# A change to a kernel

A Trainium2 kernel in Tile. Each change is traced through the code before it is run; then its result is given, and at the end why.

## The inputs

The reference program's inputs, by name, type and shape:

~~~text
x: float32 [2, 1024, 256]
ctx_1024: float32 [2, 77, 256]
L0_attn_Wq: float32 [256, 1024]
L0_attn_Wk: float32 [256, 1024]
L0_attn_Wv: float32 [256, 1024]
L0_attn_Wo: float32 [1024, 256]
L0_attn_W_feat: float32 [64, 128]
L0_xattn_Wq: float32 [256, 256]
L0_xattn_Wk: float32 [256, 256]
L0_xattn_Wv: float32 [256, 256]
L0_xattn_lambda_q1: float32 [8]
L0_xattn_lambda_q2: float32 [8]
L0_xattn_lambda_k1: float32 [8]
L0_xattn_lambda_k2: float32 [8]
L0_ffn_gate_w: float32 [16, 256]
L0_ffn_e_bias: float32 [16]
L0_ffn_gate_proj: float32 [16, 128, 256]
L0_ffn_up_proj: float32 [16, 128, 256]
L0_ffn_down_proj: float32 [16, 256, 128]
L0_ffn_shared_gate_w: float32 [128, 256]
L0_ffn_shared_up_w: float32 [128, 256]
L0_ffn_shared_down_w: float32 [256, 128]
~~~

## The kernel

This version passes the check below. Parts that the changes do not touch are left out, as marked.

~~~python
import math
from contextlib import ExitStack
import concourse.bass as bass
import concourse.tile as tile
from concourse import mybir
from concourse.bass import ts
from concourse.masks import make_identity
from concourse._compat import with_exitstack
FP = mybir.dt.float32
FR = mybir.dt.float32r
BF = mybir.dt.bfloat16
HP = mybir.dt.float16
I32 = mybir.dt.int32
U32 = mybir.dt.uint32
AF = mybir.ActivationFunctionType
ALU = mybir.AluOpType
# ... lines 17 to 27 stand in the diff
QP = 2
EPS_DEN = 1e-6
NCTX = 77
XH, XHALF, XDH = 16, 8, 16
LAMBDA_INIT = 0.8
NSTK, SR, SH = 8, 32, 4
VCH = -(-XH // 2 * NCTX // P)
VLAST = XH // 2 * NCTX - (VCH - 1) * P
XU = 2
# ... lines 37 to 44 stand in the diff
NTAB = SH + VCH * VHD + P + 2 * TMAX
FMAX = 3.4028234663852886e38
def bc(ap, shape):
    return ap.to_broadcast(shape)
def halves(h):
    return slice(h * HD, (h + 1) * HD), slice((1 - h) * HD, (2 - h) * HD)
@with_exitstack
def decoder_layer(
    ctx: ExitStack,
    tc: tile.TileContext,
    x, xT, ctxT,
    a_wq, a_wk, a_wv, a_wo, a_wf,
    x_wqT, x_wkT, x_wvT, lq1, lq2, lk1, lk2,
    gate_wT, e_bias, guT, downT, sgT, suT, sdT,
    tables,
    out,
):
    nc = tc.nc
    PSUM = bass.MemoryType.PSUM
    const = ctx.enter_context(tc.tile_pool(name="const", bufs=1))
    psum = ctx.enter_context(tc.tile_pool(name="psum", bufs=2, space=PSUM))
# ... lines 66 to 79 stand in the diff
    nc.gpsimd.memset(causal, 1.0)
    nc.gpsimd.affine_select(
        out=causal, in_=causal, pattern=[[1, P]], compare_op=ALU.is_ge,
        fill=0.0, base=0, channel_multiplier=-1,
    )
    lnf = const.tile([P, 1], FP, name="lnf")
    nc.gpsimd.memset(lnf, -0.5 * math.log(NF))
    mhalf = const.tile([P, NT], FP, name="mhalf")
    nc.gpsimd.memset(mhalf, -0.5)
    before = const.tile([P, NE, NE], FP, name="before")
    nc.gpsimd.memset(before, 1.0)
    nc.gpsimd.affine_select(
        out=before, in_=before, pattern=[[1, NE], [-1, NE]], compare_op=ALU.is_gt,
        fill=0.0, base=0, channel_multiplier=0,
    )
    tab = const.tile([P, NTAB], FP, name="tab")
    nc.sync.dma_start(out=tab, in_=tables)
    own = tab[:, 0:SH]
    vown = tab[:, SH : SH + VCH * VHD].rearrange("p (c h) -> p c h", h=VHD)
    at = SH + VCH * VHD
# ... lines 100 to 111 left out
    bias = const.tile([P, NE], FP, name="bias")
# ... lines 113 to 127 left out
    def layernorm(xb, n, who):
        mv = stats.tile([P, n, 2], FP, tag=f"mv{who}", name="mv")
        for t in range(n):
            st = stats.tile([P, 6], FP, tag=f"st{who}", name="st")
            nc.vector.bn_stats(st, xb[:, t, :])
            nc.vector.bn_aggr(mv[:, t, :], st)
        ve = stats.tile([P, n], FP, tag=f"ve{who}", name="ve")
        nc.vector.tensor_scalar(ve, mv[:, :, 1], LN_EPS, None, ALU.add)
        rstd = stats.tile([P, n], FP, tag=f"rstd{who}", name="rstd")
        nc.gpsimd.tensor_tensor(rstd, ve, mhalf[:, 0:n], ALU.pow)
        shift = stats.tile([P, n], FP, tag=f"shift{who}", name="shift")
        nc.vector.scalar_tensor_tensor(
            shift, mv[:, :, 0], -1.0, rstd, ALU.mult, ALU.mult
        )
        for t in range(n):
            nc.scalar.activation(
                xb[:, t, :], xb[:, t, :], AF.Identity,
                scale=rstd[:, t : t + 1], bias=shift[:, t : t + 1],
            )
    stats = ctx.enter_context(tc.tile_pool(name="st", bufs=2))
    w2 = ctx.enter_context(tc.tile_pool(name="w2", bufs=1))
    pb = ctx.enter_context(tc.tile_pool(name="pb", bufs=2))
    dram = ctx.enter_context(
        tc.tile_pool(name="dram", bufs=1, space=bass.MemoryType.DRAM)
    )
    p1 = ExitStack()
# ... lines 154 to 159 stand in the diff
    wf = []
    for h in range(2):
        mine, other = halves(h)
        w = w1.tile([P, NF], FP, name=f"wf{h}")
# ... lines 164 to 197 stand in the diff
                mm3(pv[:, cc, :], [
                    ((xTb[0][:, kc, ts(c, P)], xTb[1][:, kc, ts(c, P)]),
                     (wvh[0][:, kc, :], wvh[1][:, kc, :])) for kc in range(KC)
                ])
            nc.scalar.copy(
# ... lines 203 to 260 stand in the diff
                    else:
                        nc.vector.tensor_tensor(Sn, pS, S, ALU.add)
                    state[pr] = Sn
                for h in range(2):
                    nc.tensor.matmul(
                        pn[:, cc, h, :], ats[h][:, c, :], vx[:, c, 2 * hp + h, :],
                        start=True, stop=(S is None),
                    )
                    if S is not None:
                        nc.tensor.matmul(
                            pn[:, cc, h, :], qps[h][:, ts(c, P)], S[:, h, :],
                            start=False, stop=True,
                        )
            den = stats.tile([P, 2, 2], FP, tag="den", name="den")
            nc.vector.tensor_scalar(den, pn[:, :, :, HD], EPS_DEN, None, ALU.add)
            rec = stats.tile([P, 2, 2], FP, tag="rec", name="rec")
            nc.vector.reciprocal(rec, den)
            nc.vector.tensor_tensor(
                y[:, ts(c2, 2), :].rearrange("p c (h d) -> p c h d", h=2),
                pn[:, :, :, 0:HD],
                bc(rec.unsqueeze(3), [P, 2, 2, HD]),
# ... lines 282 to 300 stand in the diff
                mm3(po[:, tt, :], [
                    ((yTh[:, hp, ts(t, P)], yTl[:, hp, ts(t, P)]),
                     (woh[0][:, hp, :], woh[1][:, hp, :]))
                    for hp in range(QP)
                ])
            nc.vector.tensor_tensor(
# ... lines 307 to 313 stand in the diff
        def first_part(i, pr):
            if pr == 0:
                made["x"] = load_xT(i)
                load_x(i)
            wqk = [
                load_w(w, ALL, ts(pr, P), [P, KC, P], f"w{nm}", f"w{nm}{pr}", 2)
# ... lines 320 to 360 stand in the diff
    def load2(src, n, name):
        t = w2.tile([P, KC, n], FP, name=name)
        nc.sync.dma_start(out=t, in_=src.rearrange("(kc p) n -> p kc n", p=P))
        return t
    def cross_weights():
        xwq = w2.tile([P, KC, D], FP, name="xwq")
        nc.sync.dma_start(out=xwq, in_=x_wqT.rearrange("(kc p) n -> p kc n", p=P))
        lprod = w2.tile([P, 2, XHALF], FP, name="lprod")
        nc.vector.tensor_tensor(lprod, lam4[:, 0:2, :], lam4[:, 2:4, :], ALU.mult)
        lsum = w2.tile([P, 2], FP, name="lsum")
        nc.vector.tensor_reduce(lsum, lprod, AX.X, ALU.add)
        lexp = w2.tile([P, 2], FP, name="lexp")
        nc.scalar.activation(lexp, lsum, AF.Exp)
        nlam = w2.tile([P, 1], FP, name="nlam")
        nc.vector.tensor_scalar(
            nlam, lexp[:, 1:2], lexp[:, 0:1], LAMBDA_INIT, ALU.subtract, ALU.subtract
        )
        return xwq, nlam
    def context(b):
        cT = pb.tile([P, KC, NCTX], FP, tag="cT", name="cT", bufs=1)
# ... lines 381 to 386 stand in the diff
            for kc in range(KC):
                nc.tensor.matmul(
# ... lines 389 to 394 stand in the diff
        nc.sync.dma_start(
            out=kdr.rearrange("s g p n -> p (s g) n"),
            in_=kq.rearrange("p s g n -> p (s g) n"),
        )
        kst = pb.tile([P, NSTK, NCTX], FP, tag="e", name="kst")
        for j in range(4):
            nc.sync.dma_start(
                out=kst[ts(j, SR), :, :],
                in_=kdr[j % 2].rearrange("g (m r) n -> r (g m) n", r=SR),
            )
        kd = w2.tile([P, NSTK, SH, NCTX], FR, tag="kd", name=f"kd{b}")
        for s in range(NSTK):
            nc.gpsimd.tensor_tensor(
                kd[:, s], bc(kst[:, s, :].unsqueeze(1), [P, SH, NCTX]),
                bc(own.unsqueeze(2), [P, SH, NCTX]), ALU.mult,
# ... lines 410 to 413 left out
        for kc in range(KC):
# ... lines 415 to 417 left out
        vc = pb.tile([NCTX, D], FP, tag="t2", name="vc")
# ... lines 419 to 433 left out
            out=vf[0:VLAST, :, VCH - 1, :], in_=vdr[:, n:, :].rearrange("g p d -> p g d")
        )
        vbd = w2.tile([P, 2, VCH, VHD, XDH], FP, tag="vbd", name=f"vbd{b}")
        for g in range(2):
            for p, c in ((P, slice(0, VCH - 1)), (VLAST, slice(VCH - 1, VCH))):
                nn = c.stop - c.start
                nc.vector.tensor_tensor(
                    vbd[0:p, g, c],
                    bc(vf[0:p, g, c, :].unsqueeze(2), [p, nn, VHD, XDH]),
# ... lines 443 to 449 stand in the diff
        for kc in range(KC):
            for t in range(XU):
                nc.tensor.transpose(pt[:, kc, t, :], xb[:, t, ts(kc, P)], ident)
        nc.scalar.copy(xT_, pt.rearrange("p k t n -> p k (t n)"))
        return xT_
    def mm(out, terms):
# ... lines 456 to 468 stand in the diff
        nc.sync.dma_start(
            out=qdr.rearrange("s g p n -> p (s g) n"),
            in_=qx.rearrange("p s g n -> p (s g) n"),
        )
        qst = pb.tile([P, NSTK, n], FR, tag="qst", name="qst", bufs=2)
        for j in range(4):
            nc.gpsimd.dma_start(
                out=qst[ts(j, SR), :, :],
# ... lines 477 to 499 stand in the diff
        c = stats.tile([P, XH // 2], FP, tag="xc", name="xc")
        nc.vector.scalar_tensor_tensor(
            c, r2[:, :, 1], nlam, den.rearrange("p (h s) -> p h s", s=2)[:, :, 0],
            ALU.mult, ALU.mult,
        )
        e2 = e.rearrange("p (h s) n -> p h s n", s=2)
        d = pb.tile([P, XH // 2, NCTX], FP, tag="d", name="d")
        n = XH // 4
        for h in range(n):
            nc.vector.scalar_tensor_tensor(
                d[:, h, :], e2[:, h, 1, :], c[:, h : h + 1], e2[:, h, 0, :],
                ALU.mult, ALU.add,
            )
        nc.gpsimd.tensor_tensor(
            d[:, n:], e2[:, n:, 1, :], bc(c[:, n:].unsqueeze(2), [P, XH // 2 - n, NCTX]),
            ALU.mult,
        )
        nc.gpsimd.tensor_tensor(d[:, n:], d[:, n:], e2[:, n:, 0, :], ALU.add)
        return d.rearrange("p h n -> p (h n)"), r2[:, :, 0]
    def cross_out(i, t, g, d, r, vbd):
        parts = []
        for c0, c1 in ((0, 4), (4, VCH)):
            pd = ps([P, 4, P], "pd")
            dT = pb.tile([P, 4, P], FP, tag="t2", name="dT")
            rows = P if c1 < VCH else VLAST
# ... lines 525 to 530 left out
        po = ps([P, XH // 2 * XDH], "pxo")
        for c, rows, dTc in parts:
# ... lines 533 to 544 left out
        xb = xs[i][:, t, ts(g, XH // 2 * XDH)]
        nc.vector.tensor_tensor(xb, o.rearrange("p h d -> p (h d)"), xb, ALU.add)
    def moe_weights(pool):
# ... lines 548 to 550 left out
        for kc in range(KC):
            nc.sync.dma_start(out=sh[:, kc, 0:INTER], in_=sgT[ts(kc, P), :])
            nc.sync.dma_start(out=sh[:, kc, INTER:D], in_=suT[ts(kc, P), :])
        nc.sync.dma_start(out=sh[:, KC, :], in_=sdT)
        return gw, sh
    def rank(val, n, tag):
        other = bc(val.unsqueeze(2), [P, XU, n, n])
        mine = bc(val.unsqueeze(3), [P, XU, n, n])
        eq = pb.tile([P, XU, n, n], FP, tag="t2", name="eq")
        gt = pb.tile([P, XU, n, n], FP, tag="t2", name="gt")
        nc.vector.tensor_tensor(eq, other, mine, ALU.is_equal)
        nc.vector.tensor_tensor(
            eq, eq, bc(before[:, 0:n, 0:n].unsqueeze(1), [P, XU, n, n]), ALU.mult
        )
        nc.vector.tensor_tensor(gt, other, mine, ALU.is_gt)
        nc.vector.tensor_tensor(gt, gt, eq, ALU.add)
        rk = stats.tile([P, XU, n], FP, tag=tag, name=tag)
        nc.vector.tensor_reduce(rk, gt, AX.X, ALU.add)
# ... lines 569 to 575 stand in the diff
            nc.sync.dma_start(
                out=batch["x2"][ts(at // XU, XU * P), :].rearrange("(t p) d -> p t d", p=P),
                in_=xb,
            )
            x2 = transposed(xb, "x2")
            pl = ps([P, XU, NE], "pl")
            for t in range(XU):
                mm(pl[:, t, :], [(x2[:, kc, ts(t, P)], gw[:, kc, :]) for kc in range(KC)])
            made["x2"], made["pl"] = x2, pl
        def ranks():
            pl = made["pl"]
            sc = stats.tile([P, XU, NE], FP, tag="sc", name="sc")
            nc.scalar.activation(sc, pl, AF.Exp, scale=-1.0)
            nc.vector.tensor_scalar(sc, sc, 1.0, None, ALU.add)
            nc.vector.reciprocal(sc, sc)
            v = stats.tile([P, XU, NE], FP, tag="v", name="v")
            nc.vector.tensor_tensor(v, sc, bc(bias.unsqueeze(1), [P, XU, NE]), ALU.add)
            NTG = XU * NG
            vp = v.rearrange("p t (g a b) -> p (t g) a b", g=NG, b=2)
            mm = stats.tile([P, NTG, 2, 2], FP, tag="mm", name="mm")
# ... lines 596 to 631 left out
        def shared_expert():
            x2 = made["x2"]
            n = XU * P
            pg = ps([P, 2, n], "pgs")
            for g in range(2):
                mm(pg[:, g, :], [(shared[:, kc, ts(g, P)], x2[:, kc, :])
                                 for kc in range(KC)])
            hid = gated(pg[:, 0, :], pg[:, 1, :], pb, "s", [P, n])
            po = ps([P, XU, D], "pso")
            for t in range(XU):
                mm(po[:, t, :], [(hid[:, ts(t, P)], shared[:, KC, :])])
            nc.vector.scalar_tensor_tensor(xb, po, 0.5, xb, ALU.mult, ALU.add)
        return [logits, shared_expert, ranks]
    def gated(g, u, pool, tag, shape, bufs=1):
        th = pool.tile(shape, FP, tag=f"{tag}th", name=f"{tag}th", bufs=bufs)
        nc.scalar.activation(th, g, AF.Tanh, scale=0.5)
        nc.vector.scalar_tensor_tensor(th, th, 1.0, g, ALU.add, ALU.mult)
# ... lines 649 to 658 stand in the diff
            "rank": pb.tile([P, n, NE], FP, tag=f"brank{b}", name="brank", bufs=1),
            "sel": pb.tile([P, n, NE], BF, tag=f"bsel{b}", name="bsel", bufs=1),
        }
    def dispatch(batch):
        sel, erk = batch["sel"], batch["rank"]
        n, slots = batch["n"], batch["slots"]
        pc = ps([P, n + 1, NE], "pc")
        nc.tensor.matmul(
# ... lines 667 to 678 left out
        cmp = pb.tile([P, NE, n], FP, tag="t2", name="dcmp")
# ... lines 680 to 683 left out
        nt = stats.tile([P, NE], FP, tag="nt", name="nt")
        nc.vector.tensor_reduce(nt, cmp, AX.X, ALU.add)
        bf = pb.tile([P, NE, NE], FP, tag="t2", name="dbf")
        nc.vector.tensor_tensor(
            bf, before, bc(nt.unsqueeze(1), [P, NE, NE]), ALU.mult
        )
        t0 = stats.tile([P, NE], FP, tag="t0", name="t0")
        nc.vector.tensor_reduce(t0, bf, AX.X, ALU.add)
        t1 = stats.tile([P, NE], FP, tag="t1", name="t1")
        nc.vector.tensor_tensor(t1, t0, nt, ALU.add)
        ec = pb.tile([1, slots, NE], FP, tag="e", name="dec")
        nc.vector.tensor_tensor(
            ec, bc(t1[0:1].unsqueeze(1), [1, slots, NE]),
            bc(col[0:1, 0:slots].unsqueeze(2), [1, slots, NE]), ALU.is_le,
        )
        ef = stats.tile([1, slots], FP, tag="ef", name="ef")
# ... lines 700 to 706 stand in the diff
        nc.vector.tensor_scalar(t0, t0, float(P), None, ALU.mult)
        nc.vector.tensor_tensor(
            pos, pc[:, 0:n, :], bc(t0.unsqueeze(1), [P, n, NE]), ALU.add
        )
        oh = pb.tile([P, n, NE], FP, tag="doh", name="doh", bufs=1)
        pw = pb.tile([P, n, NE], FP, tag="dpw", name="dpw", bufs=1)
        slot = pb.tile([P, TOP_K, n], FP, tag="dslot", name="dslot", bufs=1)
        wk = pb.tile([P, TOP_K, n], FP, tag="dwk", name="dwk")
        for k in range(TOP_K):
            nc.vector.tensor_scalar(oh, erk, float(k), None, ALU.is_equal)
            for src, dst in ((pos, slot), (batch["w"], wk)):
                nc.vector.tensor_tensor(pw, oh, src, ALU.mult)
                nc.vector.tensor_reduce(dst[:, k, :], pw, AX.X, ALU.add)
        batch["wk"] = wk
        si = pb.tile([P, TOP_K, n], I32, tag="dsi", name="dsi")
# ... lines 722 to 731 left out
        pt = ps([P, slots], "ptok")
        for k in range(TOP_K):
            for t0_ in range(0, n, NT):
# ... lines 735 to 740 left out
                om = pb.tile([P, NT, slots], HP, tag="dom", name="dom")
                nc.vector.tensor_tensor(
                    om, bc(col[:, 0:slots].unsqueeze(1), [P, NT, slots]),
                    bc(sf[:, k, tt].unsqueeze(2), [P, NT, slots]), ALU.is_equal,
                )
                nc.gpsimd.tensor_tensor(
                    om, om, bc(tok[:, tt].unsqueeze(2), [P, NT, slots]), ALU.mult
                )
                for t in range(NT):
                    nc.tensor.matmul(
                        pt, oj[:, t, :], om[:, t, :],
                        start=(k + t0_ + t == 0),
                        stop=(k == TOP_K - 1 and t0_ + t == n - 1),
                    )
        ti = pb.tile([P, slots], I32, tag="dti", name="dti")
        nc.vector.tensor_copy(ti, pt)
# ... lines 757 to 765 stand in the diff
                nc.gpsimd.indirect_dma_start(
                    out=yk, out_offset=None, in_=batch["y"],
                    in_offset=bass.IndirectOffsetOnAxis(
                        ap=batch["slot"].bitcast(U32)[:, k, t : t + 1], axis=0
                    ),
                )
                nc.vector.scalar_tensor_tensor(
                    xb[:, 0, :], yk, batch["wk"][:, k, t : t + 1], xb[:, 0, :],
# ... lines 774 to 792 stand in the diff
            lag = 1
            for n in range(20):
                for j, u in enumerate(unit):
                    if n >= j * lag and next(u, None) is not None:
                        yield
        def stages(u):
            weigh(u, 0)
            yield True
            for n in range(1, 1 + 2 * XU):
                weigh(u, n)
                if len(waiting[u]) > 1:
                    waiting[u].pop(0)()
                yield True
            waiting[u].pop(0)()
            yield True
# ... lines 808 to 817 stand in the diff
                nc.gpsimd.indirect_dma_start(
                    out=xg[:, j, :], out_offset=None, in_=batch["x2"],
                    in_offset=bass.IndirectOffsetOnAxis(
                        ap=batch["token"].bitcast(U32)[:, 2 * s + j : 2 * s + j + 1],
                        axis=0,
                    ),
                )
            xgs[s] = xg
        def turn(s):
            xg = xgs.pop(s)
            px = ps([P, 2, KC, P], "pxg")
            for j in range(2):
                for kc in range(KC):
# ... lines 831 to 870 stand in the diff
                out=batch["y"][ts(s, 2 * P), :].rearrange("(j p) d -> p j d", p=P), in_=y
# ... lines 872 to 885 stand in the diff
            dispatch(groups[b])
            moe.append(experts(groups[b]))
            moe.append(combine(groups[b]))
            yield
    def step(work, due):
        while due >= 1 and work:
            if next(work[0], work) is work:
                work.pop(0)
            else:
                due -= 1
        return due if work else 0.0
    made, moe, side = {}, [], []
    main = attention()
    due = 0.0
    for i in range(NBLK):
        if i == 1:
            xwq, nlam = cross_weights()
            gw, shared = moe_weights(w2)
            groups = [new_group(b) for b in range(len(GROUPS))]
# ... lines 905 to 924 stand in the diff
_LAM = [f"L0_xattn_lambda_{s}" for s in ("q1", "q2", "k1", "k2")]
def kernel(**inputs):
    import numpy as np
    import concourse.bacc as bacc
    from concourse.bass_utils import run_bass_kernel_spmd
    a = {k: np.asarray(v) for k, v in inputs.items()}
    x = a["x"].reshape(B * T, D)
    args = {"x": x, "xT": x.T, "ctxT": a["ctx_1024"].transpose(0, 2, 1)}
    for n in _ATTN:
        args[n] = a[n]
    for n in ("Wq", "Wk", "Wv"):
        args[f"L0_xattn_{n}T"] = a[f"L0_xattn_{n}"].T
    for n in _LAM:
        args[n] = a[n].reshape(1, XHALF)
    args["gate_wT"] = a["L0_ffn_gate_w"].T
# ... lines 940 to 958 left out
    for name, v in args.items():
        v = np.ascontiguousarray(v)
        arrays[f"in_{name}"] = v
        aps.append(
            nc.dram_tensor(
# ... lines 964 to 966 left out
    aps.append(nc.dram_tensor("out_0", (B * T, D), FP, kind="ExternalOutput").ap())
# ... lines 968 to 971 left out
~~~

## The check

Each version is built for the chip and then run in the instruction-level simulator with its race detector on. The run must end, and the outputs must be finite and agree with the reference within bounds. A version can fail by a data race, a semaphore race, a deadlock, NaN or inf, wrong values, a read of memory that it has not written, or a refusal by the build. The simulator fills memory that was never written with NaN and refuses most reads of bytes that still belong to an earlier tile. Tile gives a tile its slot at its first write; tiles of one tag take their slots in the order in which the code first writes them, while other ready work may be reordered; a deadlock over slots is found when the kernel is built. The race detector takes semaphore waits and drains, with what follows from them, as order. Queue order serves between TensorE's matmuls and transposes, except in the row-tile case below; on another engine it does not order a compute instruction's write after an earlier compute instruction's read, whatever the distance. It also counts as data races, when nothing orders them, two engines on one PSUM bank and 32-partition quadrant, reads included; two matmuls from different row tiles of one tiling mode into one bank and quadrant; and two Pool instructions in which different Q7 cores both read or both write the same 16 partitions, the cores being counted from each operand's start partition. A wait on an engine's compute instruction covers its earlier compute instructions. Most reads of SBUF or PSUM bytes last written under another tensor's name are refused, padding included.

## Change 1, to the kernel above

~~~diff
--- before.py
+++ after.py
@@ -17,11 +17,10 @@
 AX = mybir.AxisListType
 P = 128
 B, T, D = 2, 1024, 256
-ROW = T // P
-SIZES = (4, 4, 4, 2, 2)
-STARTS = [sum(SIZES[:i]) for i in range(len(SIZES))]
-NBLK = len(SIZES)
-NT = max(SIZES)
+BLK = 512
+NBLK = B * T // BLK
+BPB = T // BLK
+NT = BLK // P
 KC = D // P
 H, HD, NF = 16, 64, 128
 NPAIR = H // 2
@@ -37,8 +36,8 @@
 VHD = 3
 NE, INTER = 16, 128
 TOP_K = 4
-GROUPS = ((0, 3), (3, 5))
-TMAX = max(sum(SIZES[a:b]) for a, b in GROUPS)
+GROUPS = ((0, 3), (3, 4))
+TMAX = max((b - a) * NT for a, b in GROUPS)
 NG, EPG = 4, 4
 TOPK_GROUP, SCALING = 2, 2.5
 LN_EPS = 1e-5
@@ -66,14 +65,14 @@
     BANKS = {"pj": 2, "nm": 2, "x": 4}
     PS = {
         "pj": "pv ppq ppk pfqp pfkpT pat pk pxg py",
-        "nm": "pn pS pyT po pgu",
+        "nm": "pn pS pyT po pgu pht",
         "x": "s pkx pvx pt pq pd pxo pl pgs pso pc ptok",
     }
     PS = {n: tag for tag, names in PS.items() for n in names.split()}
     def ps(shape, name):
         tag = PS[name]
         return psum.tile(shape, FP, tag=tag, name=name, bufs=BANKS[tag])
-    xs = [const.tile([P, n, D], FP, name=f"xs{i}") for i, n in enumerate(SIZES)]
+    xs = [const.tile([P, NT, D], FP, name=f"xs{i}") for i in range(NBLK)]
     ident = const.tile([P, P], FP, name="ident")
     make_identity(nc, ident)
     causal = const.tile([P, P], FP, name="causal")
@@ -154,6 +153,8 @@
     w1 = p1.enter_context(tc.tile_pool(name="w1", bufs=1))
     pa = p1.enter_context(tc.tile_pool(name="pa", bufs=2))
     ph = p1.enter_context(tc.tile_pool(name="ph", bufs=3))
+    p2 = ExitStack()
+    pw = p2.enter_context(tc.tile_pool(name="pw", bufs=2))
     wf_raw = w1.tile([P, NF], FP, name="wf_raw")
     nc.sync.dma_start(out=wf_raw[0:HD, :], in_=a_wf)
     nc.sync.dma_start(out=wf_raw[HD:P, :], in_=a_wf)
@@ -164,34 +165,32 @@
         nc.vector.tensor_copy(w[mine, :], wf_raw[mine, :])
         nc.gpsimd.memset(w[other, :], -0.5)
         wf.append(w)
-    def tokens(i):
-        return slice(STARTS[i] * P, (STARTS[i] + SIZES[i]) * P)
     def load_xT(i):
-        n = SIZES[i] * P
-        h = pa.tile([P, KC, n], FR, tag="xTh", name=f"xTh{i}", bufs=1)
-        l = pa.tile([P, KC, n], FR, tag="xTl", name=f"xTl{i}", bufs=1)
+        h = pw.tile([P, KC, BLK], FR, tag="xTh", name=f"xTh{i}", bufs=1)
+        l = pw.tile([P, KC, BLK], FR, tag="xTl", name=f"xTl{i}", bufs=1)
         for kc in range(KC):
-            raw = pa.tile([P, n], FP, tag="raw", name=f"xraw{i}", bufs=2)
-            nc.sync.dma_start(out=raw, in_=xT[ts(kc, P), tokens(i)])
+            raw = pw.tile([P, BLK], FP, tag="raw", name=f"xraw{i}", bufs=2)
+            nc.sync.dma_start(out=raw, in_=xT[ts(kc, P), ts(i, BLK)])
             split(h[:, kc, :], l[:, kc, :], raw)
         return h, l
     def load_x(i):
         nc.sync.dma_start(
-            out=xs[i], in_=x[tokens(i), :].rearrange("(t p) d -> p t d", p=P)
+            out=xs[i], in_=x[ts(i, BLK), :].rearrange("(t p) d -> p t d", p=P)
         )
     def load_w(src, rows, cols, shape, tag, name, bufs):
-        raw = pa.tile(shape, FP, tag="raw", name=f"{name}r", bufs=2)
+        raw = pw.tile(shape, FP, tag="raw", name=f"{name}r", bufs=2)
         nc.sync.dma_start(
             out=raw, in_=src[rows, cols].rearrange("(c p) n -> p c n", p=P)
         )
-        h = pa.tile(shape, FR, tag=f"{tag}h", name=f"{name}h", bufs=bufs)
-        l = pa.tile(shape, FR, tag=f"{tag}l", name=f"{name}l", bufs=bufs)
+        pool = pa if tag == "wo" else pw
+        h = pool.tile(shape, FR, tag=f"{tag}h", name=f"{name}h", bufs=bufs)
+        l = pool.tile(shape, FR, tag=f"{tag}l", name=f"{name}l", bufs=bufs)
         split(h, l, raw)
         return h, l
-    def values(xTb, wvh, nt):
-        vx = pa.tile([P, nt, 2 * QP, HD + 1], FP, tag="vx", name="vx")
+    def values(xTb, wvh):
+        vx = pa.tile([P, NT, 2 * QP, HD + 1], FP, tag="vx", name="vx")
         nc.gpsimd.memset(vx[:, :, :, HD : HD + 1], 1.0)
-        for c2 in range(nt // 2):
+        for c2 in range(NT // 2):
             pv = ps([P, 2, 2 * QP * HD], "pv")
             for cc in range(2):
                 c = 2 * c2 + cc
@@ -203,58 +202,58 @@
                 vx[:, ts(c2, 2), :, 0:HD], pv.rearrange("p c (h d) -> p c h d", d=HD)
             )
         return vx
-    def stacks(xTb, w, nm, n):
-        pp = ps([P, n], f"pp{nm}")
+    def stacks(xTb, w, nm):
+        pp = ps([P, BLK], f"pp{nm}")
         mm3(pp, [((w[0][:, kc, :], w[1][:, kc, :]),
                   (xTb[0][:, kc, :], xTb[1][:, kc, :])) for kc in range(KC)])
         out = []
         for h in range(2):
             mine, other = halves(h)
-            s = pa.tile([P, n], FP, tag="st", name=f"{nm}s{h}", bufs=6)
+            s = pa.tile([P, BLK], FP, tag="st", name=f"{nm}s{h}", bufs=6)
             nc.scalar.copy(s[mine, :], pp[mine, :])
             nc.scalar.activation(s[other, :], pp[mine, :], AF.Square)
             out.append(s)
         return out
-    def feature(s, h, nm, n):
-        pf = ps([P, n], f"pf{nm}")
+    def feature(s, h, nm):
+        pf = ps([P, BLK], f"pf{nm}")
         nc.tensor.matmul(pf, wf[h], s, start=True, stop=True)
-        f = ph.tile([P, n], FP, tag=nm, name=nm, bufs=4 if nm == "qp" else 2)
+        f = ph.tile([P, BLK], FP, tag=nm, name=nm, bufs=4 if nm == "qp" else 2)
         nc.scalar.activation(f, pf, AF.Exp, bias=lnf)
         return f
-    def inside(qp, kpT, last, nt):
-        pat = ps([P, nt, P], "pat")
-        for c in range(nt):
+    def inside(qp, kpT, last):
+        pat = ps([P, NT, P], "pat")
+        for c in range(NT):
             nc.tensor.matmul(
                 pat[:, c, :], kpT[:, ts(c, P)], qp[:, ts(c, P)], start=True, stop=True
             )
-        at = ph.tile([P, nt, P], FP, tag="at", name="at", bufs=2)
+        at = ph.tile([P, NT, P], FP, tag="at", name="at", bufs=2)
         nc.vector.scalar_tensor_tensor(
-            at, pat, FMAX, bc(causal.unsqueeze(1), [P, nt, P]), ALU.min, ALU.mult
-        )
-        n = nt - 1 if last else nt
-        pk = ps([P, nt, NF], "pk")
+            at, pat, FMAX, bc(causal.unsqueeze(1), [P, NT, P]), ALU.min, ALU.mult
+        )
+        n = NT - 1 if last else NT
+        pk = ps([P, NT, NF], "pk")
         for c in range(n):
             nc.tensor.transpose(pk[:, c, :], kpT[:, ts(c, P)], ident)
-        kp = ph.tile([P, nt, NF], FP, tag="kp", name="kp", bufs=2)
+        kp = ph.tile([P, NT, NF], FP, tag="kp", name="kp", bufs=2)
         nc.scalar.copy(kp[:, 0:n, :], pk[:, 0:n, :])
         return at, kp
     state = [None] * NPAIR
-    def outputs(pr, first, last, qps, ats, kps, vx, nt):
+    def outputs(pr, first, last, qps, ats, kps, vx, yTh, yTl):
         hp = pr % QP
-        y = pa.tile([P, nt, 2 * HD], FP, tag="y", name="y", bufs=1)
-        for c2 in range(nt // 2):
+        y = pa.tile([P, NT, 2 * HD], FP, tag="y", name="y", bufs=1)
+        for c2 in range(NT // 2):
             pn = ps([P, 2, 2, HD + 1], "pn")
             for cc in range(2):
                 c = 2 * c2 + cc
                 S = None if first and c == 0 else state[pr]
-                if not (last and c == nt - 1):
+                if not (last and c == NT - 1):
                     pS = ps([P, 2, HD + 1], "pS")
                     for h in range(2):
                         nc.tensor.matmul(
                             pS[:, h, :], kps[h][:, c, :], vx[:, c, 2 * hp + h, :],
                             start=True, stop=True,
                         )
-                    kept = {"tag": f"S{pr}", "bufs": 1} if c == nt - 1 else {"tag": "S"}
+                    kept = {"tag": f"S{pr}", "bufs": 1} if c == NT - 1 else {"tag": "S"}
                     Sn = pa.tile([P, 2, HD + 1], FP, name=f"S{pr}", **kept)
                     if S is None:
                         nc.vector.tensor_copy(Sn, pS)
@@ -282,19 +281,18 @@
                 ALU.mult,
             )
         return y
-    def turned(pr, y, yTh, yTl, nt):
+    def turned(pr, y, yTh, yTl):
         hp = pr % QP
-        pyT = ps([P, nt, P], "pyT")
-        for c in range(nt):
+        pyT = ps([P, NT, P], "pyT")
+        for c in range(NT):
             nc.tensor.transpose(pyT[:, c, :], y[:, c, :], ident)
         pyT = pyT.rearrange("p c t -> p (c t)")
         nc.scalar.copy(yTh[:, hp, :], pyT)
         nc.vector.tensor_tensor(
             yTl[:, hp, :], pyT, yTh[:, hp, :].bitcast(FP), ALU.subtract
         )
-    def projected(i, qt, yTh, yTl):
-        woh = load_w(a_wo, ts(qt, QP * P), ALL, [P, QP, D], "wo", f"wo{qt}", 1)
-        for t2 in range(SIZES[i] // 2):
+    def projected(i, qt, woh, yTh, yTl):
+        for t2 in range(NT // 2):
             po = ps([P, 2, D], "po")
             for tt in range(2):
                 t = 2 * t2 + tt
@@ -307,7 +305,7 @@
                 xs[i][:, ts(t2, 2), :], po, xs[i][:, ts(t2, 2), :], ALU.add
             )
         if qt == NPAIR // QP - 1:
-            layernorm(xs[i], SIZES[i], "a")
+            layernorm(xs[i], NT, "a")
     ALL = slice(0, D)
     def attention():
         made = {}
@@ -320,41 +318,46 @@
                 for w, nm in ((a_wq, "q"), (a_wk, "k"))
             ]
             made["stacks"] = [
-                stacks(made["x"], w, nm, SIZES[i] * P) for w, nm in zip(wqk, ("q", "k"))
+                stacks(made["x"], w, nm) for w, nm in zip(wqk, ("q", "k"))
             ]
             if pr % QP == 0:
                 qt = pr // QP
                 wvh = load_w(
                     a_wv, ALL, ts(qt, QP * P), [P, KC, QP * P], "wv", f"wv{qt}", 1
                 )
-                made["vx"] = values(made["x"], wvh, SIZES[i])
+                made["vx"] = values(made["x"], wvh)
+            else:
+                qt = pr // QP
+                made["wo"] = load_w(
+                    a_wo, ts(qt, QP * P), ALL, [P, QP, D], "wo", f"wo{qt}", 1
+                )
         order = [(i, pr) for i in range(NBLK) for pr in range(NPAIR)]
         first_part(*order[0])
         behind = None
         for n, (i, pr) in enumerate(order):
-            nt = SIZES[i]
-            first = STARTS[i] % ROW == 0
-            last = (STARTS[i] + nt) % ROW == 0
+            first = i % BPB == 0
+            last = i % BPB == BPB - 1
             (qst, kst), vx = made["stacks"], made["vx"]
             feats = [
-                (feature(qst[h], h, "qp", nt * P), feature(kst[h], h, "kpT", nt * P))
-                for h in range(2)
+                (feature(qst[h], h, "qp"), feature(kst[h], h, "kpT")) for h in range(2)
             ]
             if behind is not None:
                 turned(*behind[1])
                 if behind[0] is not None:
                     projected(*behind[0])
-            ats, kps = zip(*[inside(*feats[h], last, nt) for h in range(2)])
+            ats, kps = zip(*[inside(*feats[h], last) for h in range(2)])
             if n + 1 < len(order):
                 first_part(*order[n + 1])
+                if n + 2 == len(order):
+                    yield "loaded"
             if pr % QP == 0:
-                yTh = pa.tile([P, QP, nt * P], FR, tag="yTh", name="yTh", bufs=1)
-                yTl = pa.tile([P, QP, nt * P], FR, tag="yTl", name="yTl", bufs=1)
+                yTh = pa.tile([P, QP, BLK], FR, tag="yTh", name="yTh", bufs=1)
+                yTl = pa.tile([P, QP, BLK], FR, tag="yTl", name="yTl", bufs=1)
             y = outputs(
-                pr, first, last, [f[0] for f in feats], ats, kps, vx, nt
-            )
-            done = (i, pr // QP, yTh, yTl) if pr % QP == QP - 1 else None
-            behind = (done, (pr, y, yTh, yTl, nt))
+                pr, first, last, [f[0] for f in feats], ats, kps, vx, yTh, yTl
+            )
+            done = (i, pr // QP, made["wo"], yTh, yTl) if pr % QP == QP - 1 else None
+            behind = (done, (pr, y, yTh, yTl))
             yield i
         turned(*behind[1])
         projected(*behind[0])
@@ -381,6 +384,7 @@
         nc.sync.dma_start(out=cT, in_=ctxT[b].rearrange("(kc p) n -> p kc n", p=P))
         xwk = pb.tile([P, KC, D], FP, tag="e", name="xwk")
         nc.sync.dma_start(out=xwk, in_=x_wkT.rearrange("(kc p) n -> p kc n", p=P))
+        kx = w2.tile([P, 2, SH, NCTX], FP, tag="kx", name=f"kx{b}")
         kq = pb.tile([P, 2, 2, NCTX], FP, tag="t2", name="kq")
         for g in range(2):
             pk = ps([P, NCTX], "pkx")
@@ -389,6 +393,10 @@
                     pk, xwk[:, kc, ts(g, P)], cT[:, kc, :],
                     start=(kc == 0), stop=(kc == KC - 1),
                 )
+            nc.vector.tensor_tensor(
+                kx[:, g], bc(pk.unsqueeze(1), [P, SH, NCTX]),
+                bc(own.unsqueeze(2), [P, SH, NCTX]), ALU.mult,
+            )
             nc.vector.tensor_copy(kq[:, 0, g, :].bitcast(FR), pk)
             nc.vector.tensor_tensor(kq[:, 1, g, :], pk, kq[:, 0, g, :], ALU.subtract)
         kdr = dram.tile([2, 2, P, NCTX], FP, name=f"kdr{b}")
@@ -443,7 +451,7 @@
                     bc(vown[0:p, c, :].unsqueeze(3), [p, nn, VHD, XDH]),
                     ALU.mult,
                 )
-        return kd, vbd
+        return (kd, kx), vbd
     def transposed(xb, nm):
         xT_ = pb.tile([P, KC, XU * P], FP, tag="xa", name=nm)
         pt = ps([P, KC, XU, P], "pt")
@@ -456,13 +464,16 @@
         for n, (l, r) in enumerate(terms):
             nc.tensor.matmul(out, l, r, start=(n == 0), stop=(n == len(terms) - 1))
     SCALE = 1.0 / math.sqrt(XHALF)
-    def cross_queries(i, u, xwq):
+    def cross_queries(i, u, xwq, direct):
         x1 = transposed(xs[i][:, ts(u, XU), :], "x1")
         n = XU * P
         qx = pb.tile([P, 2, 2, n], FP, tag="e", name="qx")
         pq = ps([P, 2, n], "pq")
         for g in range(2):
             mm(pq[:, g, :], [(xwq[:, kc, ts(g, P)], x1[:, kc, :]) for kc in range(KC)])
+        if direct:
+            nc.scalar.copy(qx[:, 0], pq)
+            return qx[:, 0]
         nc.scalar.copy(qx[:, 0].bitcast(FR), pq)
         nc.vector.tensor_tensor(qx[:, 1], pq, qx[:, 0], ALU.subtract)
         qdr = dram.tile([2, 2, P, n], FP, name=f"qdr{i}{u}")
@@ -477,23 +488,42 @@
                 in_=qdr[j // 2].rearrange("g (m r) n -> r (g m) n", r=SR),
             )
         return qst
-    def cross_weigh(qst, g, kd, nlam):
+    def cross_weigh(qst, g, kd, nlam, spread, direct):
+        def scores(g, m):
+            s = ps([P, SH, NCTX], "s")
+            if direct:
+                rows = ts(m, SR)
+                q, k = qst[rows, g, :], kd[1][rows, g]
+            else:
+                q, k = qst[:, g * NSTK // 2 + m, :], kd[0][:, g * NSTK // 2 + m]
+            nc.tensor.matmul(s, q, k, start=True, stop=True)
+            return s
         e = pb.tile([P, XH, NCTX], FP, tag="e", name="e")
-        mx = stats.tile([P, XH], FP, tag="mx", name="mx")
-        for m in range(NSTK // 2):
-            s = ps([P, SH, NCTX], "s")
-            nc.tensor.matmul(
-                s, qst[:, g * NSTK // 2 + m, :], kd[:, g * NSTK // 2 + m],
-                start=True, stop=True,
-            )
-            hs = ts(m, SH)
-            nc.vector.tensor_reduce(mx[:, hs], s, AX.X, ALU.max)
-            nc.vector.tensor_tensor(
-                e[:, hs, :], s, bc(mx[:, hs].unsqueeze(2), [P, SH, NCTX]), ALU.subtract
-            )
-        nc.scalar.activation(e, e, AF.Exp, scale=SCALE)
         den = stats.tile([P, XH], FP, tag="xden", name="xden")
-        nc.vector.tensor_reduce(den, e, AX.X, ALU.add)
+        if spread:
+            nm = stats.tile([P, XH], FP, tag="mx", name="nm")
+            for m in range(NSTK // 2):
+                s = scores(g, m)
+                hs = ts(m, SH)
+                nc.vector.tensor_reduce(nm[:, hs], s, AX.X, ALU.max)
+                nc.vector.tensor_scalar(nm[:, hs], nm[:, hs], -SCALE, None, ALU.mult)
+                for j in range(SH):
+                    h = m * SH + j
+                    nc.scalar.activation(
+                        e[:, h, :], s[:, j, :], AF.Exp, scale=SCALE,
+                        bias=nm[:, h : h + 1], accum_out=den[:, h : h + 1],
+                    )
+        else:
+            mx = stats.tile([P, XH], FP, tag="mx", name="mx")
+            for m in range(NSTK // 2):
+                s = scores(g, m)
+                hs = ts(m, SH)
+                nc.vector.tensor_reduce(mx[:, hs], s, AX.X, ALU.max)
+                nc.vector.tensor_tensor(
+                    e[:, hs, :], s, bc(mx[:, hs].unsqueeze(2), [P, SH, NCTX]), ALU.subtract
+                )
+            nc.scalar.activation(e, e, AF.Exp, scale=SCALE)
+            nc.vector.tensor_reduce(den, e, AX.X, ALU.add)
         r = stats.tile([P, XH], FP, tag="xr", name="xr", bufs=3)
         nc.vector.reciprocal(r, den)
         r2 = r.rearrange("p (h s) -> p h s", s=2)
@@ -569,7 +599,7 @@
         return rk
     def route(i, u, gw, shared, batch):
         xb = xs[i][:, ts(u, XU), :]
-        at = STARTS[i] - batch["tile"] + u * XU
+        at = (i - batch["block"]) * NT + u * XU
         made = {}
         def logits():
             layernorm(xb, XU, "x")
@@ -649,10 +679,10 @@
         nc.vector.tensor_tensor(th, th, u, ALU.mult)
         return th
     def new_group(b):
-        n = sum(SIZES[slice(*GROUPS[b])])
+        n = (GROUPS[b][1] - GROUPS[b][0]) * NT
         slots = n * TOP_K + NE
         return {
-            "tile": STARTS[GROUPS[b][0]], "n": n, "slots": slots,
+            "block": GROUPS[b][0], "n": n, "slots": slots,
             "x2": dram.tile([n * P, D], FP, name=f"x2d{b}"),
             "y": dram.tile([slots * P, D], FP, name=f"yd{b}"),
             "w": pb.tile([P, n, NE], FP, tag=f"bw{b}", name="bw", bufs=1),
@@ -700,7 +730,7 @@
         nc.vector.tensor_reduce(ef, ec, AX.X, ALU.add)
         ei = pb.tile([1, slots], I32, tag="ei", name="ei")
         nc.vector.tensor_scalar(
-            ei, ef, float(NE - 1), None, ALU.min
+            ei, ef, float(NE - 1), float(D), ALU.min, ALU.mult
         )
         batch["expert"] = ei
         pos = pb.tile([P, n, NE], FP, tag="dpos", name="dpos", bufs=1)
@@ -757,9 +787,7 @@
         batch["token"] = ti
     def combine(batch):
         for t in range(batch["n"]):
-            at = batch["tile"] + t
-            i = max(j for j in range(NBLK) if STARTS[j] <= at)
-            ti = at - STARTS[i]
+            i, ti = batch["block"] + t // NT, t % NT
             xb = xs[i][:, ti : ti + 1, :]
             for k in range(TOP_K):
                 yk = pe.tile([P, D], FP, tag="yk", name="yk", bufs=8)
@@ -774,19 +802,20 @@
                     ALU.mult, ALU.add,
                 )
             layernorm(xb, 1, "c")
-            nc.sync.dma_start(out=out[ts(at, P), :], in_=xb[:, 0, :])
+            nc.sync.dma_start(out=out[ts(i * NT + ti, P), :], in_=xb[:, 0, :])
             yield
     def cross(i, ctxb, batch):
         kd, vbd = ctxb
+        tail = i == NBLK - 1
         def weigh(u, n):
             if n == 0:
-                qsts[u] = cross_queries(i, u, xwq)
+                qsts[u] = cross_queries(i, u, xwq, True and tail)
                 return
             t, g = u * XU + (n - 1) // 2, (n - 1) % 2
-            d, r = cross_weigh(qsts[u][:, :, ts(t % XU, P)], g, kd, nlam)
+            d, r = cross_weigh(qsts[u][:, :, ts(t % XU, P)], g, kd, nlam, True and tail, True and tail)
             waiting[u].append(lambda: cross_out(i, t, g, d, r, vbd))
         def units():
-            unit = [stages(u) for u in range(SIZES[i] // XU)]
+            unit = [stages(u) for u in range(NT // XU)]
             for u in unit:
                 next(u)
                 yield
@@ -808,10 +837,26 @@
             for part in route(i, u, gw, shared, batch):
                 part()
                 yield True
-        qsts, waiting = {}, [[] for _ in range(SIZES[i] // XU)]
+        qsts, waiting = {}, ([], [])
         yield from units()
+    def expert_weights():
+        gu = w3.tile([P, KC, NE, D], FP, name="wgu")
+        dn = w3.tile([P, NE, D], FP, name="wdn")
+        EH = 4
+        for e0 in range(0, NE, EH):
+            es = slice(e0, e0 + EH)
+            for kc in range(KC):
+                nc.sync.dma_start(
+                    out=gu[:, kc, es, :],
+                    in_=guT[es, ts(kc, P), :].rearrange("e p n -> p e n"),
+                )
+            nc.sync.dma_start(
+                out=dn[:, es, :], in_=downT[es, :, :].rearrange("e p n -> p e n")
+            )
+        return gu.rearrange("p c e d -> p c (e d)"), dn.rearrange("p e d -> p (e d)")
     def experts(batch):
-        xgs, xts, hids, gus, dns, regs = {}, {}, {}, {}, {}, {}
+        gu, dn = made["experts"]
+        xgs, xts, hids, regs = {}, {}, {}, {}
         def gather(s):
             xg = pe.tile([P, 2, D], FP, tag="xg", name="xg", bufs=4)
             for j in range(2):
@@ -831,40 +876,33 @@
                     nc.tensor.transpose(px[:, j, kc, :], xg[:, j, ts(kc, P)], ident)
             xts[s] = pe.tile([P, 2, KC, P], FP, tag="xgT", name="xgT", bufs=3)
             nc.scalar.copy(xts[s], px)
-        def load(s):
+        def up(s):
             if s % EL == 0:
                 _, regs[s // EL] = nc.values_load_multi_w_load_instructions(
                     batch["expert"][0:1, 2 * s : 2 * (s + EL)],
-                    engines=[mybir.EngineType.SP], min_val=0, max_val=NE - 1,
+                    engines=[mybir.EngineType.PE], min_val=0, max_val=(NE - 1) * D,
                     skip_runtime_bounds_check_because="clamped where it is computed",
                 )
-            gus[s], dns[s] = [], []
+            xT_ = xts.pop(s)
+            pg = ps([P, 2, 2, INTER], "pgu")
             for j in range(2):
                 r = regs[s // EL][2 * (s % EL) + j]
-                gu = pe.tile([P, KC, D], FP, tag="gu", name="gu", bufs=12)
-                nc.sync.dma_start(
-                    out=gu,
-                    in_=guT[bass.ds(r, 1), :, :].rearrange("e (k p) n -> p (e k) n", p=P),
-                )
-                dn = pe.tile([P, D], FP, tag="dn", name="dn", bufs=12)
-                nc.sync.dma_start(
-                    out=dn, in_=downT[bass.ds(r, 1), :, :].rearrange("e p n -> p (e n)")
-                )
-                gus[s].append(gu)
-                dns[s].append(dn)
-        def up(s):
-            xT_, gu = xts.pop(s), gus.pop(s)
-            pg = ps([P, 2, 2, P], "pgu")
+                mm(pg[:, j].rearrange("p h i -> p (h i)"), [
+                    (xT_[:, j, kc, :], gu[:, kc, bass.ds(r, D)]) for kc in range(KC)
+                ])
+            hids[s] = gated(pg[:, :, 0], pg[:, :, 1], pe, "e", [P, 2, INTER], 2)
+        def over(s):
+            pt = ps([P, 2, P], "pht")
             for j in range(2):
-                for h in range(2):
-                    mm(pg[:, h, j, :], [(gu[j][:, kc, ts(h, INTER)], xT_[:, j, kc, :])
-                                        for kc in range(KC)])
-            hids[s] = gated(pg[:, 0], pg[:, 1], pe, "e", [P, 2, P], 2)
+                nc.tensor.transpose(pt[:, j, :], hids[s][:, j, :], ident)
+            hids[s] = pe.tile([P, 2, P], FP, tag="hT", name="hT", bufs=2)
+            nc.scalar.copy(hids[s], pt)
         def down(s):
-            hid, dn = hids.pop(s), dns.pop(s)
+            hid = hids.pop(s)
             py = ps([P, 2, D], "py")
             for j in range(2):
-                mm(py[:, j, :], [(hid[:, j, :], dn[j])])
+                r = regs[s // EL][2 * (s % EL) + j]
+                mm(py[:, j, :], [(hid[:, j, :], dn[:, bass.ds(r, D)])])
             y = pe.tile([P, 2, D], FP, tag="ey", name="ey", bufs=3)
             nc.scalar.copy(y, py)
             nc.sync.dma_start(
@@ -872,14 +910,14 @@
             )
         EL = 4
         n = batch["slots"] // 2
-        for s in range(n + 4):
-            for stage, ahead in ((load, 0), (gather, 0), (turn, 2), (up, 3), (down, 4)):
+        for s in range(n + 5):
+            for stage, ahead in ((gather, 0), (turn, 2), (up, 3), (over, 4), (down, 5)):
                 if 0 <= s - ahead < n:
                     stage(s - ahead)
             yield
     def behind(i):
-        if STARTS[i] % ROW == 0:
-            made["ctx"] = context(STARTS[i] // ROW)
+        if i % BPB == 0:
+            made["ctx"] = context(i // BPB)
         b = [i < g[1] for g in GROUPS].index(True)
         yield from cross(i, made["ctx"], groups[b])
         if i == GROUPS[b][1] - 1:
@@ -905,20 +943,26 @@
         if i > 0:
             side.append(behind(i - 1))
         for _ in range(NPAIR):
-            next(main)
+            if next(main) == "loaded":
+                p2.close()
+                w3 = ctx.enter_context(
+                    tc.tile_pool(name="w3", bufs=1, side="right", reuse_waits="tile")
+                )
+                made["experts"] = expert_weights()
+                next(main)
             due = step(side, due + 2.5)
     next(main, None)
     p1.close()
+    pe = ctx.enter_context(tc.tile_pool(name="pe", bufs=2, reuse_waits="tile"))
     step(side, 100)
-    pe = ctx.enter_context(tc.tile_pool(name="pe", bufs=2))
     side.append(behind(NBLK - 1))
     due = 0.0
     while side:
         step(side, 1)
-        due = step(moe, due + 3)
+        due = step(moe, due + 2)
     last, rest = moe[-2:], moe[:-2]
     due = 0.0
-    while last:
+    while last or rest:
         step(last, 1)
         due = step(rest, due + 1)
 _ATTN = ["L0_attn_Wq", "L0_attn_Wk", "L0_attn_Wv", "L0_attn_Wo", "L0_attn_W_feat"]
~~~

### Trace

1. The diff, in order.
 - Blocks become uniform: BLK=512, NBLK=4, BPB=2, NT=4. GROUPS=((0,3),(3,4)), TMAX=12.
 - PSUM tag "nm" gains "pht". `xs` gets 4 tiles of [P,4,256].
 - A new pool `pw` under `p2` takes xTh/xTl, raw and the q/k/v weights. The wo weights stay in `pa`, loaded in the odd pair's `first_part`.
 - The attention helpers lose `nt`/`n`. A yield of "loaded" is added.
 - `context` writes a new tile `kx` [P,2,SH,NCTX] and returns `(kd, kx), vbd`.
 - `cross_queries` gains `direct`, returning `qx[:, 0]` of tag "e". `cross_weigh` gains `spread` and `direct`.
 - `route`, `new_group` and `combine` are re-indexed. `ei` is multiplied by D.
 - `cross` sets `tail = i == NBLK - 1` and passes `True and tail`.
 - `expert_weights` fills a right-side pool `w3`. `experts` uses PE registers, transposes the hidden tile in `over` and has five lags.
 - The main loop closes `p2` at "loaded". `pe` opens before `step(side, 100)`. The last loop also drains `rest`.

2. Indices. `at = (i - batch["block"]) * NT + u * XU` gives 0 for i=0,u=0; 6 for i=1,u=1; 10 for i=2,u=1 (tiles 10, 11 of 12); and 0 and 2 for i=3. `combine` with t=11 gives i=2, ti=3 and out row tile 11. For group 1, t=3 gives i=3, ti=3 and row tile 15. Slots are 12*4+16=64 and 4*4+16=32, both even and divisible by 8. The indices close.

3. Is `pw` read after `p2.close()`? "loaded" comes when n+2 == 32, so n=30, after `first_part` of pair 31 has issued its last loads and their consumers, among them `stacks`. Pair 30 is even, so `made["vx"]` exists already, in `pa`. Pair 31's wo load is in that same `first_part`, and its split tiles are in `pa`. Steps n=30 and 31 then read only `pa` and `ph` tiles. Nothing touches `pw` afterwards.

4. Is `pe` or `made["experts"]` used before it exists? `experts` is a generator, so its body starts only when `moe` is stepped, in the loops after `pe`. The "loaded" yield has by then filled `made["experts"]`. This closes.

5. Expert operands. `ei` = min(ef,15)*256, at most 3840, and `gu` has 16*256=4096 columns, so `bass.ds(r, D)` ends at 4096. `pg` is 512 fp32 over two j, 2048 bytes, one bank. `gated` gets [P,2,128] views. `over` transposes into "pht", 1024 bytes, and copies to `hT`. `down` at s+5 still finds `regs[s // EL]`, because the dict is never popped. This closes.

6. PSUM row tiles in the direct path. `rows = ts(m, SR)` places m=0..3 at partitions 0, 32, 64, 96, so four row tiles. Could two write one bank and quadrant? Each call takes `s = ps([P, SH, NCTX], "s")`, 1232 bytes, padded to a bank of its own; a reused bank waits for the former tile's readers, which waited for its matmul. The Trainium skill's PSUM page says different row tiles must not share a bank at once; separate tiles meet that.

7. `kx` bytes. For each g, `kx[:, g]` is written from `pk` times `own`, whole [P,SH,NCTX], before either g is read at i=3. The context for b=1 is made at i=2, and its `kx` is written under that name. Operands: one PSUM input and one SBUF input on VectorE. Closed.

8. The spread branch: `tensor_reduce` on VectorE reads `s`, the scaled `nm` follows, then ScalarE reads `s` with bias `nm`. The bias orders the two engines on the bank. All 16 columns of `den` are written (m*4+j = 0..15) before the reciprocal.

9. How long does the direct query tile live? `qx = pb.tile([P, 2, 2, n], FP, tag="e", name="qx")` has no `bufs`, and `pb` is opened with `bufs=2`, so tag "e" has two slots. In the old path `qx` was read by the copy into `qdr` and released; `qst`, of tag "qst", lived on. In the direct path `return qx[:, 0]` is stored in `qsts[u]` and read by every score matmul of that unit.

10. Trip by trip for i=3, where tail is True. `unit` has NT//XU = 2 generators. `for u in unit: next(u)` runs `weigh(u, 0)` for both.
 - u=0: qx0 is first written by `nc.scalar.copy(qx[:, 0], pq)` and takes one "e" slot.
 - u=1: qx1 takes the second "e" slot. Both are now held.
 - Next, `weigh(0, 1)` calls `cross_weigh` with t=0, g=0 and asks for `e = pb.tile([P, XH, NCTX], FP, tag="e", name="e")`, the third tile. Its first write is the Exp activation for m=0, j=0.

11. Can either slot be freed before that write? qx0 is released after its last reader. Its readers are the score matmuls of `weigh(0, 1)` to `weigh(0, 4)`: 4 calls times 4 m, 16 matmuls. Those of u=1 keep qx1 likewise. The question is whether all 16 could run ahead of the first activation. Each writes an `s` tile of PSUM tag "x", which has 4 banks. An `s` is released only after its Exp activations have read it, and those write `e`. So at most four matmuls of qx0 run; the fifth waits for an `s` bank, that bank for an activation, the activation for an "e" slot, and the slot for the sixteenth matmul on qx0. The cycle is closed.

12. Does reordering open it? Tiles of one tag are first written in code order, so qx0 and qx1 come before this `e`. Interleaving unit 1 only adds more readers and more `e` tiles. The earlier "e" users (`kst`, `xwk`, `dec`) can add no slot. For i=0..2 `direct` is False, `qx` is released after its store and the cycle is absent; i=3 always runs through `side.append(behind(NBLK - 1))`.

13. Space: `w3` adds 32768+16384 bytes per partition against about 24 KiB released by `pw`; the left-out allocations prevent a total.

14. Weighing: indices, banks, registers and pool lifetimes close, and a space refusal cannot be shown. The slot cycle on tag "e" at the last block holds on every schedule and is found when the kernel is built. The forecast is a deadlock over slots.

Verdict before the run: it deadlocks (chance of passing: 4 in 100).

### Result

The version deadlocked.

~~~text
DeadlockException: Deadlock detected!
Tile e_8031 (needed by I-8038, InstActivation from kernel.py::512) is waiting for a slot of tag 'e' (without tag= or offset=, a tile's tag is its name) of pool 'pb' (bufs=2); all of that tag's slots are held by qx_7942, qx_7970.
Tile s_8142 (needed by I-8143, InstMatmult from kernel.py::499) is waiting for a slot of tag 'x' of pool 'psum' (bufs=4); all of that tag's slots are held by s_8034, s_8042, s_8050, s_8058.
If the tiles on a line above must be live at the same time, raise bufs= for their tag or give some of them another tag.
  line 1012, in kernel: with tile.TileContext(nc, schedule_with_timeline_sim=True) as tc:
~~~

## Trying a fix

Steps 9 to 12 found it: `qx_7942` and `qx_7970` hold both slots of tag 'e' while `e_8031` waits, and `s_8142` is the fifth score tile behind the four held of tag 'x'. The long-lived direct queries need slots apart from 'e'; tag "qst", idle in this block, has two.

~~~diff
--- before.py
+++ after.py
@@ -468,11 +468,12 @@
         x1 = transposed(xs[i][:, ts(u, XU), :], "x1")
         n = XU * P
-        qx = pb.tile([P, 2, 2, n], FP, tag="e", name="qx")
         pq = ps([P, 2, n], "pq")
         for g in range(2):
             mm(pq[:, g, :], [(xwq[:, kc, ts(g, P)], x1[:, kc, :]) for kc in range(KC)])
         if direct:
-            nc.scalar.copy(qx[:, 0], pq)
-            return qx[:, 0]
+            qd = pb.tile([P, 2, n], FP, tag="qst", name="qd", bufs=2)
+            nc.scalar.copy(qd, pq)
+            return qd
+        qx = pb.tile([P, 2, 2, n], FP, tag="e", name="qx")
         nc.scalar.copy(qx[:, 0].bitcast(FR), pq)
         nc.vector.tensor_tensor(qx[:, 1], pq, qx[:, 0], ALU.subtract)
~~~

Both direct query tiles now occupy "qst", whose earlier tiles have all their readers in blocks 0 to 2, before block 3 in code order. Each takes 2048 bytes per partition in a slot already sized at 8192, so the space total does not grow. The "e" slots then turn over as each `d` is formed. What remains is a fault hidden so far: the "d" and "x" tiles of interleaved units, or the order of accesses around the new expert pools. The unit rotation is that of the passing kernel, so a pass is likely. Chance of passing: 82 in 100.

The patched version passed the check.

The run confirms that the direct queries can live in "qst" with `spread`, `kx` and the expert path kept, and that the build fits; the patched version was not run on a chip. It cures the fault for the check and takes back no part of the change. It gives up one freedom: the last block's queries wait for slots that block 2's `qst` tiles used. The message also names raising `bufs=` for the tag; that was not tried, and the left-out allocations leave open whether the space would allow it.

## Why change 1 failed

The rule comes from `bufs` and the message: tiles of one tag that must live together need as many slots, and a tile that their readers' progress depends on counts among them. Before the change `qx` left tag "e" once it was stored to `qdr`, and the long-lived copy, `qst`, had a tag and two slots of its own.

On a chip. The build stops while the instructions are being ordered, so no program exists and nothing reaches a chip.

The trace in hindsight. Steps 9 to 12 decided it: the tag of `qx`, the two units started first, the cycle through four score banks, and the fixed order of first writes.

Step 3 is false in "then read only `pa` and `ph` tiles": the feature matmul also reads `wf`, a `w1` tile, and the projection adds into `xs`, a `const` tile. Its conclusion that `pw` is not touched still stands.

Step 13 left the space total open because allocations are left out. The patched version keeps `expert_weights` and the pools as the change wrote them and passes, so the space suffices. No second fault showed.

To carry over. When a change returns a temporary tile to callers instead of copying it out, count the tiles of its tag that must now live together, against `bufs`, including any tile of that tag that must be written before its last reader can run.
